# A change to a kernel

A Trainium2 kernel in Tile for eight cores. Each change is traced through the code before it is run; then its result is given, and at the end why.

## The inputs

From the reference program:

~~~python
kernel_name = 'mk_conv_seq_d1_conv_nchw256_07e6e9'
_drawn_inputs = setup_float32
def setup_float32(seed: int = 0):
    np.random.seed(seed)
    _w = jnp.asarray
    def _rec_inputs():
        import jax
        import jax.numpy as jnp
        _gk = jax.random.key(0)
        x = -0.0002422 + 1 * jax.random.normal(jax.random.fold_in(_gk, 1), (64, 256, 64, 25), jnp.float32)
        return x
    x = _rec_inputs()
    def _L0_conv_setup():
        import jax, jax.numpy as jnp
        import numpy as np
        PSP_SIZES = (1, 4, 8, 16)
        def conv1x1(x, w, b):
            return jnp.einsum('bctv,oc->botv', x, w) + b[None, :, None, None]
        def psp(feats):
            n, c, t, v = feats.shape
            f = feats.reshape(n * v, c, t)
            outs = []
            for s in PSP_SIZES:
                p = f.reshape(n * v, c, s, t // s).mean(axis=-1)
                outs.append(p.reshape(n, c, s * v))
            return jnp.concatenate(outs, axis=-1)
        key = jax.random.key(0)
        ks = jax.random.split(key, 8)
        B, C, T, V = (64, 256, 64, 25)
        C2 = C // 2
        std = 0.02
        return {'x': jax.random.normal(ks[0], (B, C, T, V), dtype=jnp.float32), 'g_w': jax.random.normal(ks[1], (C2, C), dtype=jnp.float32) * std, 'g_b': jnp.zeros((C2,), dtype=jnp.float32), 'theta_w': jax.random.normal(ks[2], (C2, C), dtype=jnp.float32) * std, 'theta_b': jnp.zeros((C2,), dtype=jnp.float32), 'W_w': jax.random.normal(ks[3], (C, C2), dtype=jnp.float32) * std, 'W_b': jnp.zeros((C,), dtype=jnp.float32), 'bn_gamma': jnp.ones((C,), dtype=jnp.float32), 'bn_beta': jnp.zeros((C,), dtype=jnp.float32), 'bn_mean': jnp.zeros((C,), dtype=jnp.float32), 'bn_var': jnp.ones((C,), dtype=jnp.float32)}
    _L0_conv_all = _L0_conv_setup()
    _L0_conv_in = {k: v for k, v in _L0_conv_all.items() if k in ('g_w', 'g_b', 'theta_w', 'theta_b', 'W_w', 'W_b', 'bn_gamma', 'bn_beta', 'bn_mean', 'bn_var', )}
    del _L0_conv_all
    return {
        "x": x,
        "L0_conv_g_w": _L0_conv_in["g_w"],
        "L0_conv_g_b": _L0_conv_in["g_b"],
        "L0_conv_theta_w": _L0_conv_in["theta_w"],
        "L0_conv_theta_b": _L0_conv_in["theta_b"],
        "L0_conv_W_w": _L0_conv_in["W_w"],
        "L0_conv_W_b": _L0_conv_in["W_b"],
        "L0_conv_bn_gamma": _L0_conv_in["bn_gamma"],
        "L0_conv_bn_beta": _L0_conv_in["bn_beta"],
        "L0_conv_bn_mean": _L0_conv_in["bn_mean"],
        "L0_conv_bn_var": _L0_conv_in["bn_var"],
    }
def setup_float32(seed=0):
    import zlib
    import numpy as np
    out = dict(_drawn_inputs(seed))
    spreads = {'L0_conv_g_b': (0.0, 0.8),
     'L0_conv_theta_b': (0.0, 0.1),
     'L0_conv_W_b': (0.0, 0.1),
     'L0_conv_bn_gamma': (1.0, 0.2),
     'L0_conv_bn_beta': (0.0, 0.1),
     'L0_conv_bn_mean': (0.0, 0.1),
     'L0_conv_bn_var': (1.0, 0.2)}
    factors = {'L0_conv_g_w': 8.0, 'L0_conv_theta_w': 8.0, 'L0_conv_W_w': 8.0}
    for name, (base, spread) in spreads.items():
        noise = np.random.default_rng([zlib.crc32(name.encode()), seed]).standard_normal(out[name].shape)
        drawn = base * np.exp(spread * noise) if base else spread * noise
        out[name] = jnp.asarray(drawn.astype(out[name].dtype))
    for name, factor in factors.items():
        out[name] = (out[name] * factor).astype(out[name].dtype)
    return out
def setup_inputs():
    return {k: jnp.asarray(v).astype(jnp.bfloat16) for k, v in setup_float32(0).items()}
~~~

## The kernel

This version passes the check below.

~~~python
import concourse.tile as tile
from concourse import mybir, bass, masks
from concourse.libnrt import CoreAddress, get_dma_mask_from_physical, logical_to_physical_core_id
BF = mybir.dt.bfloat16
F32 = mybir.dt.float32
ET = mybir.EngineType
ACTF = mybir.ActivationFunctionType
ALU = mybir.AluOpType
AX = mybir.AxisListType
P = 128
NB = 8
N = 1600
H = 800
Q = 400
NS = 2
ST = 6
def build(NB, R, off, flex=True):
    ops = {}
    def op(key, engs, deps, pr, acq=None, rel=None, t0=0.0):
        ops[key] = dict(key=key, engs=engs, deps=deps, pr=pr, acq=acq, rel=rel, t0=t0)
    A, D, G, E = "A", "D", "G", "P"
    MM = 0.205
    for b in range(NB):
        B = b * R - (off['s0'] if b == 0 else 0) - (off['s1'] if b == 1 else 0)
        x0 = [4.4, 5.4] if b == 0 else [7.0 + 2.45 * b] * 2
        for h in range(2):
            op(("th", b, h), {E: 4 * MM}, [("tw",)] if b == 0 else ([("f", b - 1, 11 if b == 1 else off["gth"])] + ([("f", b - 2, 11)] if b > 1 else [])), B + off["th"] + h, acq=("th", b, h), t0=x0[h])
            op(("the", b, h), {A: .81, D: .96} if flex else {A: .81}, [("th", b, h)], B + off["th"] + h + .5, rel=("th", b, h), t0=(6.5 if b == 0 else 0))
        if b == 0:
            for h in range(2):
                op(("g", b, h), {E: 4 * MM}, [("gw",)], B + off["pp"] + h, acq=("g", b, h), t0=x0[h])
                op(("s4", b, h), {D: .9}, [("g", b, h)], B + off["pp"] + h + .5, rel=("g", b, h))
            op(("ph4", b), {A: .52}, [("s4", b, 0), ("s4", b, 1)], B + off["pp"] + 2, t0=6.5)
        else:
            for k in range(2):
                for i in range(3):
                    op(("x4", b, k, i), {G: 1.0 if i == 2 else 1.16}, ([("x4", b, k, i - 1)] if i else ([("x4", b, 0, 2)] if k else ([("f", b - 1, off["gx"]), ("x4", b - 1, 1, 2)] if b > 1 else [("ph4", 0)]))) + ([("pp", b - 1)] if b > 1 and i == 2 else []), B + off["x4"] + k + .3 * i, t0=x0[1])
            op(("pp", b), {E: 2 * MM}, [("x4", b, 1, 2), ("x4", b, 0, 2)], B + off["pp"], acq=("pp", b))
            op(("ph4", b), {A: .48, D: .5} if flex else {A: .48}, [("pp", b)] + [("f", b - 2, 11), ("pg", b - 2)] if b > 1 else [("pp", b)], B + off["pp"] + .5, rel=("pp", b))
        psd = [.56, .67, .39, .42, .27, .20, .25]
        for i in range(7):
            op(("ps", b, i), {G: psd[i]}, [("ph4", b)] if i == 0 else [("ps", b, {1: 0, 2: 0, 3: 2, 4: 2, 5: 4, 6: 5}[i])] + ([("f", b - 2, 11), ("pg", b - 2)] if b > 1 else []) + ([("ps", b - 1, 6)] if b and i == 0 else []), B + off["ps"] + .3 * i)
        op(("pg", b), {E: .45}, [("ps", b, i) for i in range(7)], B + off["pg"], acq=("pg", b))
        op(("gt", b), {D: .47}, [("pg", b)] + ([("gs", b - 2, 1, 0), ("gs", b - 2, 1, 1)] if b > 1 else []), B + off["pg"] + .5, rel=("pg", b))
        for u in range(12):
            t, h = divmod(u, 2)
            dp = [("the", b, h), ("ph4", b)] + ([("ps", b, 1)] if t >= 3 else []) + ([("ps", b, 3), ("ps", b, 6)] if t >= 4 else [])
            if u: dp.append(("f", b, u - 1))
            op(("f", b, u), {E: 2 * MM}, dp, B + off["f"] + u * off["fs"], acq=("f", b, u))
            op(("m", b, u), {D: .9}, [("f", b, u)], B + off["f"] + u * off["fs"] + .1)
            op(("x", b, u), {A: .905}, [("m", b, u)] + ([("y", b - 2, h, t)] if b > 1 else []), B + off["f"] + u * off["fs"] + .2, rel=("f", b, u))
        for gi, (t0, t1) in enumerate(((0, 4), (4, 6))):
            o = B + off["st%d" % gi]
            n = (b, gi)
            us = range(2 * t0, 2 * t1)
            fast = b in (0, NB - 1) and gi == 1
            C = D if fast else G
            op(("mt",) + n, {D: .15}, [("m", b, u) for u in us] + ([("gs", b - 2, gi, 0), ("gs", b - 2, gi, 1)] if b > 1 else []), o)
            op(("d",) + n, {C: .2}, [("mt",) + n], o)
            op(("w",) + n, {A: .1}, [("d",) + n], o)
            op(("q",) + n, {C: .2}, [("w",) + n] + [("x", b, u) for u in us], o)
            op(("zt",) + n, {C: .2}, [("q",) + n], o)
            op(("rz",) + n, {D: .11}, [("zt",) + n], o)
            op(("rr",) + n, {C: .2}, [("rz",) + n], o)
            for h in range(2):
                op(("gs", b, gi, h), {D: .34} if fast and h == 0 else {G: .99 if gi == 0 else .57}, [("rr",) + n, ("gt", b)] + ([("y", b - 1, h, t1 - 1)] if b else []), o + .1 * h)
        for h in range(2):
            for t in range(6):
                op(("y", b, h, t), {E: 2 * MM}, [("gs", b, 0 if t < 4 else 1, h), ("x", b, 2 * t + h)] + ([("y", b, h, t - 1)] if t else []), B + off["y"] + h + .1 * t, acq=("y", b, h) if t == 0 else None)
            op(("ym", b, h), {D: .9}, [("y", b, h, 5)], B + off["y"] + 1 + h)
            op(("yx", b, h), {A: .905}, [("ym", b, h)] + ([("z", b - 1, h, 0), ("z", b - 1, h, 1)] if b else []), B + off["y"] + 1.1 + h, rel=("y", b, h))
        o = B + off["z"]
        op(("yt", b), {D: .15}, [("ym", b, 0), ("ym", b, 1)], o)
        op(("yw", b), {A: .1}, [("yt", b)], o)
        op(("yq", b), {D: .2}, [("yw", b), ("yx", b, 0), ("yx", b, 1)], o)
        op(("yr", b), {D: .32}, [("yq", b)], o)
        for h in range(2):
            op(("wr", b, h), {D: .2}, [("yr", b)] + ([("ct",)] if b == 0 else [("z", b - 1, h, 0), ("z", b - 1, h, 1)]), o + .1)
            for k in range(2):
                if b in (0, NB - 1):
                    op(("zd", b, h, k), {E: 2 * MM}, [("ct",)] + [("y", b, hh, 5) for hh in range(2)], o + .2 + h + .1 * k, acq=("z", b, h, k))
                    op(("z", b, h, k), {E: 2 * MM}, [("zd", b, h, k), ("wr", b, h), ("yx", b, h)], o + .2 + h + .1 * k)
                else:
                    op(("z", b, h, k), {E: 4 * MM}, [("wr", b, h), ("yx", b, h)], o + .2 + h + .1 * k, acq=("z", b, h, k))
                op(("ze", b, h, k), {A: .81, D: .96}, [("z", b, h, k)], o + .3 + h + .1 * k, rel=("z", b, h, k))
        op(("send", b), {G: .7}, [("ze", b, h, k) for h in range(2) for k in range(2)], o + 2)
        if b + 2 < NB:
            op(("cred", b), {G: .5}, [("send", b + 1)], B + off["f"] + 100, t0=0)
            ops[("cred", b)]["delay"] = off["cred"]
    op(("tw",), {D: .2}, [], -100, t0=4.2)
    op(("gw",), {D: .2}, [], -100, t0=5.1)
    op(("c1",), {G: 3.5}, [], 8, t0=9)
    op(("ctp",), {E: .42}, [("c1",)], 9, acq=("ct",))
    op(("ct",), {D: .2}, [("ctp",)], 9, rel=("ct",))
    return ops
def plan(ops, nslots=4, reserve=1, fmax=3, win=.15, thr=2):
    LAT = {("P", "D"): .2, ("P", "A"): .2, ("P", "G"): .2}
    succ = {k: [] for k in ops}
    nd = {}
    ready = {}
    for k, o in ops.items():
        o["deps"] = list(dict.fromkeys(o["deps"]))
        nd[k] = len(o["deps"])
        for d in o["deps"]:
            succ[d].append(k)
        ready[k] = {e: o["t0"] for e in o["engs"]}
    avail = {k: None for k in ops if nd[k] == 0}
    free = {e: 0.0 for e in "PADG"}
    slots = {i: 0.0 for i in range(nslots)}
    held = {}
    out = []
    while avail:
        best = None
        nfreeF = sum(1 for k in held if k[0] == "f")
        cand = []
        for k in avail:
            o = ops[k]
            for e in o["engs"]:
                st = max(free[e], ready[k][e])
                if o["acq"]:
                    if not slots: continue
                    if k[0] == "f" and (nfreeF >= fmax or len(slots) < reserve + 1): continue
                    st = max(st, min(slots.values()))
                cand.append((st, o["pr"], k, e))
        st0 = min(c[0] for c in cand)
        st, pr, k, e = min(((max(c[0], st0), c[1], c[2], c[3], c[0]) for c in cand if c[0] <= st0 + 1e-9), key=lambda c: c[1])[:4]
        o = ops[k]
        alts = [c for c in cand if c[3] == e and c[1] < pr - thr and c[0] < st + win and not (ops[c[2]]["acq"])]
        if alts:
            st, pr, k, e = min(alts, key=lambda c: c[1]); o = ops[k]
        en = st + o["engs"][e]
        free[e] = en
        sl = None
        if o["acq"]:
            sl = min(slots, key=lambda i: slots[i])
            del slots[sl]
            held[o["acq"]] = sl
        if o["rel"]:
            s = held.pop(o["rel"])
            slots[s] = en + .06
        del avail[k]
        out.append((st, en, e, k, sl))
        for d in succ[k]:
            nd[d] -= 1
            for e2 in ready[d]:
                l = LAT.get((e, e2), .12) if e2 != e else (0.0 if e == "P" else .1 if e in "G" else 0.06)
                ready[d][e2] = max(ready[d][e2], en + l + ops[d].get("delay", 0))
            if nd[d] == 0:
                avail[d] = None
    assert len(out) == len(ops), len(out)
    out.sort(key=lambda r: r[0])
    return out
OFF = {'th': -9.4, 'x4': -10.33, 'pp': -7.69, 'ps': 1.73, 'pg': -4.16, 'f': -3.61, 'fs': 1.27, 'st0': 5.77, 'st1': 6.62, 'y': 18.44, 'z': 19.26, 'cred': 9, 's0': 0.19, 's1': -0.85, 'gth': 7, 'gx': 2, 'win': 0.15, 'thr': 0, 'R': 16.56, 'rs': 0, 'fm': 2}
def sched():
    ops = build(NB, OFF["R"], OFF)
    order = plan(ops, 4, OFF["rs"], OFF["fm"], OFF["win"], OFF["thr"])
    took, held = {}, []
    for t0, t1, e, key, sl in order:
        if ops[key]["acq"]:
            took[ops[key]["acq"]] = sl, t0
        if ops[key]["rel"]:
            held.append(took.pop(ops[key]["rel"]) + (t1 + 0.1,))
    return order, held
def input_shard_spec():
    return {"x": (("core_a", "core_b", "hbm"), None, None, None)}
def _peer(arm, rank):
    lg = arm.logical - arm.logical % 8 + rank
    ph = logical_to_physical_core_id(lg, arm.node_id_4)
    return ph, CoreAddress.from_physical(ph)
def kernel(tc, ins, outs):
    nc = tc.nc
    out = outs[0]
    pre = "L0_conv_"
    xv = ins["x"][:].rearrange("b (k p) t v -> b p k (t v)", p=P)
    ov = out[:].rearrange("b (k p) t v -> b p k (t v)", p=P)
    import contextlib
    with contextlib.ExitStack() as es:
        pool = lambda name, bufs: es.enter_context(tc.sbuf_pool(name=name, bufs=bufs))
        cst = pool("cst", 1)
        rp = pool("recvp", 1)
        wk = pool("wk", 1)
        psp = es.enter_context(tc.psum_pool(name="psp", bufs=1))
        recv = [rp.tile([P, 7, 2, N], BF, name=f"recv{i}") for i in range(NS)]
        xt = [rp.tile([P, 2, N], BF, name=f"x{b}") for b in range(NB)]
        ps = [psp.tile([P, 2, 512], F32, name=f"ps{i}") for i in range(4)]
        two = lambda shape, dt, n: [wk.tile(shape, dt, name=f"{n}{i}") for i in range(2)]
        es.enter_context(tc.manual_schedule())
        for h in range(2):
            nc.sync.dma_start(out=xt[0][:, :, h * H:(h + 1) * H], in_=xv[0][:, :, h * H:(h + 1) * H])
        gw = cst.tile([P, 256], BF, name="gw")
        tw = cst.tile([P, 256], BF, name="tw")
        ww = cst.tile([P, 2, P], BF, name="ww")
        vec = cst.tile([P, 12], BF, name="vec")
        vf = cst.tile([P, 12], F32, name="vf")
        nc.scalar.dma_start(out=tw[:], in_=ins[pre + "theta_w"][:])
        nc.scalar.dma_start(out=gw[:], in_=ins[pre + "g_w"][:])
        cols = {}
        c = 0
        for nm in ("theta_b", "g_b"):
            nc.gpsimd.dma_start(out=vf[:, c:c + 1], in_=ins[pre + nm][:].rearrange("(p o) -> p o", o=1))
            cols[nm] = c
            c += 1
        ident = cst.tile([P, P], BF, name="ident")
        masks.make_identity(nc, ident[:])
        nc.sync.dma_start(out=ww[:], in_=ins[pre + "W_w"][:].rearrange("(k p) c -> p k c", p=P))
        for nm in ("W_b", "bn_gamma", "bn_beta", "bn_mean", "bn_var"):
            nc.sync.dma_start(out=vec[:, c:c + 2], in_=ins[pre + nm][:].rearrange("(k p) -> p k", p=P),
                              allow_slow_non_contiguous=True)
            cols[nm] = c
            c += 2
        for b in range(1, NB):
            nc.sync.dma_start(out=xt[b][:], in_=xv[b])
        V = lambda nm, n=2: vf[:, cols[nm]:cols[nm] + n]
        tb = V("theta_b", 1)
        gb = V("g_b", 1)
        gwT = cst.tile([P, 2, P], BF, name="gwT")
        twT = cst.tile([P, 2, P], BF, name="twT")
        wT = cst.tile([P, 256], BF, name="wT")
        wsc = cst.tile([P, 2, P], BF, name="wsc")
        diag = cst.tile([P, 2, P], BF, name="diag")
        ve = cst.tile([P, 2], F32, name="ve")
        half = cst.tile([P, 2], F32, name="half")
        inv = cst.tile([P, 2], F32, name="inv")
        scl = cst.tile([P, 2], F32, name="scl")
        zb = cst.tile([P, 2], F32, name="zb")
        warm = cst.tile([P, 1], F32, name="warm")
        wz = cst.tile([P, 128], BF, name="wz")
        nc.vector.memset(wz[:], 0.0)
        nc.vector.memset(half[:], -0.5)
        nc.scalar.activation(warm[:], half[:, 0:1], ACTF.Exp)
        phis = two([P, ST * P], BF, "phi")
        for t in phis:
            nc.vector.memset(t[:, 725:], 0.0)
        def spin(n, i):
            for _ in range(n):
                nc.tensor.matmul(ps[i][:, 1, 400:512], wz[:, :P], wz[:, :112], start=True, stop=True)
        for _ in range(32):
            nc.tensor.matmul(ps[3][:, 0, :P], wz[:, :P], wz[:], start=True, stop=True)
        f32v = lambda i: ps[i][:, :, :Q]
        bfv = lambda i, t: ps[i][:, 0].bitcast(BF)[:, :t * P].rearrange("p (t q) -> p t q", t=t)
        v2 = lambda ap: ap.rearrange("p (j q) -> p j q", j=2)
        act = nc.scalar
        dve = nc.vector
        gp = nc.gpsimd
        mm = nc.tensor.matmul
        th = two([P, 2, H], BF, "th")
        gT = two([P, ST, P], BF, "gT")
        E = two([P, ST, 2, H], BF, "E")
        x4 = wk.tile([P, 2, Q], BF, name="x4")
        ta = wk.tile([P, Q], F32, name="ta")
        tb2 = wk.tile([P, Q], F32, name="tb2")
        s8 = wk.tile([P, 200], F32, name="s8")
        s16 = wk.tile([P, 100], F32, name="s16")
        s32 = wk.tile([P, 50], F32, name="s32")
        s64 = wk.tile([P, 25], F32, name="s64")
        gs = wk.tile([P, 2, ST, P], BF, name="gs")
        Ey = wk.tile([P, 2, H], BF, name="Ey")
        wr = wk.tile([P, 2, 256], BF, name="wr")
        nm = wk.tile([P, NB, ST, 2], F32, name="nm")
        zs = wk.tile([P, NB, ST, 2], F32, name="zs")
        nmy = wk.tile([P, NB, 2], F32, name="nmy")
        zy = wk.tile([P, NB, 2], F32, name="zy")
        st = {n: two([P, ST] + ([2] if n in "dwqr" else []), F32, "st" + n) for n in "mdwqzur"}
        sy = {n: two([P, 2 if n in "wqr" else 1], F32, "sy" + n) for n in "mwqzur"}
        slot = {}
        def run(key, e, sl, cc):
            k0, b, a = key[0], key[1] if len(key) > 1 else None, key[2:]
            eng = {"A": act, "D": dve, "G": gp}.get(e)
            if k0 in ("tw", "gw"):
                src, dst = (tw, twT) if k0 == "tw" else (gw, gwT)
                i = 0 if k0 == "tw" else 1
                pt = bfv(i, 2)
                for k in range(2):
                    nc.tensor.transpose(pt[:, k], src[:, k * P:(k + 1) * P], ident[:])
                dve.tensor_copy(dst[:], pt)
            elif k0 == "c1":
                gp.tensor_copy(vf[:, 2:], vec[:, 2:])
                gp.tensor_scalar(ve[:], V("bn_var"), 1e-5, None, ALU.add)
                gp.tensor_tensor(inv[:], ve[:], half[:], ALU.pow)
                gp.tensor_tensor(scl[:], inv[:], V("bn_gamma"), ALU.mult)
                gp.tensor_tensor(zb[:], V("W_b"), V("bn_mean"), ALU.subtract)
                gp.tensor_tensor(zb[:], zb[:], scl[:], ALU.mult)
                gp.tensor_tensor(zb[:], zb[:], V("bn_beta"), ALU.add)
                for k in range(2):
                    sb = scl[:, k:k + 1].to_broadcast([P, P])
                    gp.tensor_tensor(wsc[:, k], ww[:, k], sb, ALU.mult)
                    gp.tensor_tensor(diag[:, k], ident[:], sb, ALU.mult)
            elif k0 == "ctp":
                slot[("ct",)] = sl
                for k in range(2):
                    nc.tensor.transpose(bfv(sl, 2)[:, k], wsc[:, k], ident[:])
            elif k0 == "ct":
                dve.tensor_copy(v2(wT[:]), bfv(slot[key], 2))
            elif k0 in ("th", "g"):
                h, = a
                slot[key] = sl
                w = twT if k0 == "th" else gwT
                for k in range(2):
                    for j in range(2):
                        mm(ps[sl][:, j, :Q], w[:, k], xt[b][:, k, h * H + j * Q:h * H + (j + 1) * Q],
                           start=(k == 0), stop=(k == 1))
            elif k0 == "the":
                src, dst = f32v(slot[("th", b) + a]), v2(th[b % 2][:, a[0]])
                if e == "A":
                    act.activation(dst, src, ACTF.Identity, bias=tb)
                else:
                    dve.tensor_scalar(dst, src, tb, None, ALU.add)
            elif k0 == "s4":
                h, = a
                dve.tensor_reduce(v2(ta[:, h * 200:(h + 1) * 200]),
                                  f32v(slot[("g", b, h)]).rearrange("p j (q f) -> p j q f", f=4), AX.X, ALU.add)
            elif k0 == "x4":
                k, i = a
                xr = xt[b][:, k].rearrange("p (q f) -> p q f", f=4)
                if i == 0:
                    gp.tensor_tensor(ta[:], xr[:, :, 0], xr[:, :, 1], ALU.add)
                elif i == 1:
                    gp.tensor_tensor(tb2[:], xr[:, :, 2], xr[:, :, 3], ALU.add)
                else:
                    gp.tensor_tensor(x4[:, k], ta[:], tb2[:], ALU.add)
            elif k0 == "pp":
                slot[key] = sl
                for k in range(2):
                    mm(ps[sl][:, 0, :Q], gwT[:, k], x4[:, k], start=(k == 0), stop=(k == 1))
            elif k0 == "ph4":
                src = ta[:] if b == 0 else ps[slot[("pp", b)]][:, 0, :Q]
                dst = phis[b % 2][:, 0:400]
                if e == "A":
                    act.activation(dst, src, ACTF.Identity, bias=gb, scale=0.25)
                else:
                    dve.tensor_scalar(dst, src, 0.25, gb, ALU.mult, ALU.add)
            elif k0 == "ps":
                phi = phis[b % 2]
                r = lambda ap: ap.rearrange("p (q f) -> p q f", f=2)
                add = lambda o, i: gp.tensor_tensor(o, r(i)[:, :, 0], r(i)[:, :, 1], ALU.add)
                i, = a
                if i == 0:
                    add(s8[:], phi[:, 0:400])
                elif i == 1:
                    gp.tensor_scalar(phi[:, 400:600], s8[:], 0.5, None, ALU.mult)
                elif i == 2:
                    add(s16[:], s8[:])
                elif i == 3:
                    gp.tensor_scalar(phi[:, 600:700], s16[:], 0.25, None, ALU.mult)
                elif i == 4:
                    add(s32[:], s16[:])
                elif i == 5:
                    add(s64[:], s32[:])
                else:
                    gp.tensor_scalar(phi[:, 700:725], s64[:], 1.0 / 16, None, ALU.mult)
            elif k0 == "pg":
                slot[key] = sl
                for t in range(ST):
                    nc.tensor.transpose(bfv(sl, ST)[:, t], phis[b % 2][:, t * P:(t + 1) * P], ident[:])
            elif k0 == "gt":
                dve.tensor_copy(gT[b % 2][:], bfv(slot[("pg", b)], ST))
            elif k0 == "f":
                slot[key] = sl
                t, h = divmod(a[0], 2)
                for j in range(2):
                    mm(ps[sl][:, j, :Q], phis[b % 2][:, t * P:(t + 1) * P], th[b % 2][:, h, j * Q:(j + 1) * Q],
                       start=True, stop=True)
            elif k0 == "m":
                t, h = divmod(a[0], 2)
                dve.tensor_reduce(nm[:, b, t, h:h + 1], f32v(slot[("f", b) + a]), AX.XY, ALU.max, negate=True)
            elif k0 == "x":
                t, h = divmod(a[0], 2)
                act.activation(v2(E[b % 2][:, t, h]), f32v(slot[("f", b) + a]), ACTF.Exp,
                               bias=nm[:, b, t, h:h + 1], accum_out=zs[:, b, t, h:h + 1])
            elif k0 in ("mt", "d", "w", "q", "zt", "rz", "rr"):
                t0, t1 = ((0, 4), (4, 6))[a[0]]
                g = t1 - t0
                T = {n: st[n][b % 2][:, t0:t1] for n in st}
                nmv, zsv = nm[:, b, t0:t1], zs[:, b, t0:t1]
                bc = lambda ap: ap.unsqueeze(2).to_broadcast([P, g, 2])
                if k0 == "mt":
                    dve.tensor_tensor(T["m"], nmv[:, :, 0], nmv[:, :, 1], ALU.min)
                elif k0 == "d":
                    eng.tensor_tensor(T["d"], bc(T["m"]), nmv, ALU.subtract)
                elif k0 == "w":
                    act.activation(T["w"], T["d"], ACTF.Exp)
                elif k0 == "q":
                    eng.tensor_tensor(T["q"], T["w"], zsv, ALU.mult)
                elif k0 == "zt":
                    eng.tensor_tensor(T["z"], T["q"][:, :, 0], T["q"][:, :, 1], ALU.add)
                elif k0 == "rz":
                    dve.reciprocal(T["u"], T["z"])
                else:
                    eng.tensor_tensor(T["r"], T["w"], bc(T["u"]), ALU.mult)
            elif k0 == "gs":
                gi, h = a
                t0, t1 = ((0, 4), (4, 6))[gi]
                eng.tensor_tensor(gs[:, h, t0:t1], gT[b % 2][:, t0:t1],
                                  st["r"][b % 2][:, t0:t1, h:h + 1].to_broadcast([P, t1 - t0, P]), ALU.mult)
            elif k0 == "y":
                h, t = a
                if t == 0:
                    slot[("y", b, h)] = sl
                for j in range(2):
                    mm(ps[slot[("y", b, h)]][:, j, :Q], gs[:, h, t], E[b % 2][:, t, h, j * Q:(j + 1) * Q],
                       start=(t == 0), stop=(t == ST - 1))
            elif k0 == "ym":
                h, = a
                dve.tensor_reduce(nmy[:, b, h:h + 1], f32v(slot[("y", b, h)]), AX.XY, ALU.max, negate=True)
            elif k0 == "yx":
                h, = a
                act.activation(v2(Ey[:, h]), f32v(slot[("y", b, h)]), ACTF.Exp,
                               bias=nmy[:, b, h:h + 1], accum_out=zy[:, b, h:h + 1])
            elif k0 in ("yt", "yw", "yq", "yr"):
                T = {n: sy[n][b % 2][:] for n in sy}
                if k0 == "yt":
                    dve.tensor_tensor(T["m"], nmy[:, b, 0:1], nmy[:, b, 1:2], ALU.min)
                elif k0 == "yw":
                    act.activation(T["w"], nmy[:, b], ACTF.Exp, scale=-1.0, bias=T["m"])
                elif k0 == "yq":
                    dve.tensor_tensor_reduce(T["q"], T["w"], zy[:, b], 1.0, 0.0, ALU.mult, ALU.add, T["z"])
                else:
                    dve.reciprocal(T["u"], T["z"])
                    dve.tensor_scalar(T["r"], T["w"], T["u"], None, ALU.mult)
            elif k0 == "wr":
                h, = a
                dve.tensor_scalar(wr[:, h], wT[:], sy["r"][b % 2][:, h:h + 1], None, ALU.mult)
            elif k0 in ("zd", "z"):
                h, k = a
                if sl is not None:
                    slot[("z",) + key[1:]] = sl
                i = slot[("z",) + key[1:]]
                if sl is not None:
                    for j in range(2):
                        mm(ps[i][:, j, :Q], diag[:, k], xt[b][:, k, h * H + j * Q:h * H + (j + 1) * Q], start=True, stop=False)
                if k0 == "z":
                    for j in range(2):
                        mm(ps[i][:, j, :Q], wr[:, h, k * P:(k + 1) * P], Ey[:, h, j * Q:(j + 1) * Q], start=False, stop=True)
            elif k0 == "ze":
                h, k = a
                src, dst = f32v(slot[("z", b, h, k)]), v2(xt[b][:, k, h * H:(h + 1) * H])
                if e == "A":
                    act.activation(dst, src, ACTF.Relu, bias=zb[:, k:k + 1])
                else:
                    dve.tensor_scalar(dst, src, zb[:, k:k + 1], 0.0, ALU.add, ALU.max)
            elif k0 == "send":
                send(b, cc)
            elif k0 == "cred":
                credits(b, cc)
            else:
                assert 0, key
        def credits(b, cc):
            if b + NS >= NB:
                return
            credit = cc.sems[7 * NS:]
            for arm in tc.SwitchCoreId([ET.Pool], n=128):
                if arm.logical % 8 == 0:
                    pl = b % NS
                    for s in range(1, 8):
                        ph, ca = _peer(arm, s)
                        m = get_dma_mask_from_physical(arm.pa.phys, ph)
                        cc.remote_sem_update(credit[pl], pid=ca.pnc, routing_id=ca.rid, dma_engine_mask=m & -m,
                                             release=[recv[pl][:, s - 1]])
        def send(b, cc):
            z = xt[b]
            data = cc.sems[:7 * NS]
            credit = cc.sems[7 * NS:]
            sl = b % NS
            for arm in tc.SwitchCoreId([ET.Pool, ET.SP], n=128):
                rank = arm.logical % 8
                me = arm.pa
                if rank == 0:
                    nc.sync.dma_start(out=ov[b], in_=z[:])
                    for s in range(1, 8):
                        ph, _ = _peer(arm, s)
                        tot = bin(get_dma_mask_from_physical(ph, me.phys)).count("1")
                        cc.wait_inc(data[sl * 7 + s - 1], tot, acquire=[recv[sl][:, s - 1]])
                        nc.sync.dma_start(out=ov[s * NB + b], in_=recv[sl][:, s - 1])
                else:
                    ph0, p0 = _peer(arm, 0)
                    m = get_dma_mask_from_physical(me.phys, ph0)
                    if b >= NS:
                        cc.wait_inc(credit[sl], 1, block_collective=True)
                    cc.remote_dma(recv[sl][:, rank - 1], z[:], remote_sem=data[sl * 7 + rank - 1],
                                  pid=p0.pnc, routing_id=p0.rid, dma_engine_mask=m)
        with tc.collective(replica_groups=[list(range(8))], sems=8 * NS, shared_outs=[r[:] for r in recv]) as cc:
            end = 0.0
            order, held = sched()
            for t0, t1, e, key, sl in order:
                if e == "P":
                    idle = [i for i in range(4) if not any(i == j and a < t0 and z > end for j, a, z in held)]
                    if t0 - end > 0.3 and end > 0 and idle:
                        spin(int((t0 - end - 0.15) / 0.075), idle[0])
                    end = t1
                run(key, e, sl, cc)
~~~

## The check

Each version is built for the chip and then run in the instruction-level simulator with its race detector on. The run must end, and the outputs must be finite and agree with the reference within bounds. A version can fail by a data race, a semaphore race, a deadlock, NaN or inf, wrong values, a read of memory that it has not written, or a refusal by the build. The simulator fills memory that was never written with NaN and refuses most reads of bytes that still belong to an earlier tile. Tile gives a tile its slot at its first write; tiles of one tag take their slots in the order in which the code first writes them, while other ready work may be reordered; a deadlock over slots is found when the kernel is built.

## Change 1, to the kernel above

~~~diff
--- before.py
+++ after.py
@@ -85,8 +85,9 @@
                 op(("ze", b, h, k), {A: .81, D: .96}, [("z", b, h, k)], o + .3 + h + .1 * k, rel=("z", b, h, k))
         op(("send", b), {G: .7}, [("ze", b, h, k) for h in range(2) for k in range(2)], o + 2)
         if b + 2 < NB:
-            op(("cred", b), {G: .5}, [("send", b + 1)], B + off["f"] + 100, t0=0)
-            ops[("cred", b)]["delay"] = off["cred"]
+            for i in range(2):
+                op(("cred", b, i), {G: .4}, [("send", b + i)], B + off["f"] + 100)
+                ops[("cred", b, i)]["delay"] = (13, 2.5)[i]
     op(("tw",), {D: .2}, [], -100, t0=4.2)
     op(("gw",), {D: .2}, [], -100, t0=5.1)
     op(("c1",), {G: 3.5}, [], 8, t0=9)
@@ -441,21 +442,20 @@
             elif k0 == "send":
                 send(b, cc)
             elif k0 == "cred":
-                credits(b, cc)
+                credits(b, a[0], cc)
             else:
                 assert 0, key
-        def credits(b, cc):
-            if b + NS >= NB:
-                return
-            credit = cc.sems[7 * NS:]
+        def credits(b, part, cc):
+            credit, mine = cc.sems[7 * NS:8 * NS], cc.sems[8 * NS]
+            pl = b % NS
             for arm in tc.SwitchCoreId([ET.Pool], n=128):
                 if arm.logical % 8 == 0:
-                    pl = b % NS
-                    for s in range(1, 8):
+                    who = ((1, 2, 3), (4, 5, 6, 7))[part]
+                    for s in who:
                         ph, ca = _peer(arm, s)
                         m = get_dma_mask_from_physical(arm.pa.phys, ph)
                         cc.remote_sem_update(credit[pl], pid=ca.pnc, routing_id=ca.rid, dma_engine_mask=m & -m,
-                                             release=[recv[pl][:, s - 1]])
+                                             local_sem=mine, release=[recv[pl][:, s - 1]])
         def send(b, cc):
             z = xt[b]
             data = cc.sems[:7 * NS]
@@ -465,12 +465,17 @@
                 rank = arm.logical % 8
                 me = arm.pa
                 if rank == 0:
-                    nc.sync.dma_start(out=ov[b], in_=z[:])
+                    if b == 0:
+                        nc.sync.dma_start(out=ov[b], in_=z[:])
+                    if b == NB - 1:
+                        cc.wait_inc(cc.sems[8 * NS], 7 * (NB - NS), block_collective=True)
                     for s in range(1, 8):
                         ph, _ = _peer(arm, s)
                         tot = bin(get_dma_mask_from_physical(ph, me.phys)).count("1")
                         cc.wait_inc(data[sl * 7 + s - 1], tot, acquire=[recv[sl][:, s - 1]])
                         nc.sync.dma_start(out=ov[s * NB + b], in_=recv[sl][:, s - 1])
+                    if b:
+                        nc.sync.dma_start(out=ov[b], in_=z[:])
                 else:
                     ph0, p0 = _peer(arm, 0)
                     m = get_dma_mask_from_physical(me.phys, ph0)
@@ -478,7 +483,7 @@
                         cc.wait_inc(credit[sl], 1, block_collective=True)
                     cc.remote_dma(recv[sl][:, rank - 1], z[:], remote_sem=data[sl * 7 + rank - 1],
                                   pid=p0.pnc, routing_id=p0.rid, dma_engine_mask=m)
-        with tc.collective(replica_groups=[list(range(8))], sems=8 * NS, shared_outs=[r[:] for r in recv]) as cc:
+        with tc.collective(replica_groups=[list(range(8))], sems=8 * NS + 1, shared_outs=[r[:] for r in recv]) as cc:
             end = 0.0
             order, held = sched()
             for t0, t1, e, key, sl in order:
~~~

### Trace

1. The diff, hunk by hunk.
- `build`: one op `("cred", b)` becomes `("cred", b, 0)` and `("cred", b, 1)`, with deps `send(b)` and `send(b+1)`, delays 13 and 2.5, each 0.4 on Pool.
- `run` and `credits`: a part index selects ranks 1-3 or 4-7. The early return goes. `local_sem=mine` is added, with `mine = cc.sems[16]`.
- `send`, rank 0: the store of `ov[b]` moves behind the seven receives for b>0. At b=7 a `wait_inc(cc.sems[16], 42, block_collective=True)` is added.
- `sems` goes from 16 to 17. No tile, pool, PSUM shape or tag changes.

2. Names and indices. With NS=2, `data = cc.sems[:14]`, indices 0 to 13. In `credits`, `credit = cc.sems[14:16]`, and `mine` is index 16, the last of 17. `send` keeps `credit = cc.sems[7 * NS:]`, which now has three members, but it is indexed only by `sl` in {0,1}. No index aliases `mine`. The key `("cred", b, i)` gives `a = (i,)` in `run`, so `credits(b, a[0], cc)` receives 0 or 1. No other op names a `cred` key in its deps, so the renamed keys leave no dangling `succ` entry.

3. Was the early return needed? It was `if b + NS >= NB: return`. The ops exist only under `if b + 2 < NB`, so b runs 0..5 and the return never fired. This closes at that guard.

4. Credit counts per receiver. Take b=0, pl=0: part 0 updates ranks 1, 2, 3 and part 1 updates 4, 5, 6, 7, which is each rank once on `credit[0]`. At b=2 each rank not 0 executes `cc.wait_inc(credit[sl], 1, block_collective=True)` once. A middle trip, b=3, pl=1, serves the wait at b=5. The last, b=5, pl=1, serves the wait at b=7. Each slot gets three credits (b=0,2,4 and b=1,3,5) and three waits (2,4,6 and 3,5,7). The mask `m & -m` has one bit, which matches the wait for 1.

5. Can two credits for one slot be outstanding, so that a wait is met by the wrong one? Credit b+2 to rank s is released by `release=[recv[pl][:, s - 1]]`, after the store from that slot. That store follows `wait_inc(data[...], tot, acquire=...)` for b+2, and that data is sent by rank s only after its wait on credit b. The chain is complete for each s separately, so splitting the ranks leaves it intact.

6. Is a slot overwritten before it has been read? For rank 2, b=0: the read is `nc.sync.dma_start(out=ov[16], in_=recv[0][:, 1])`, and the release on `recv[0][:, 1]` holds the update until that read is done. This requires `cred(0,0)` to be traced after `send(0)`, and the new dep `("send", b + i)` with i=0 gives exactly that. For part 1 the dep is `send(b+1)`, and consecutive sends are ordered through the z and y chains, so `send(b)` also precedes.

7. The opposite order: could `cred(b,i)` be planned after `send(b+2)`? Then the release would also cover the read of b+2, which waits for data that waits for this credit, a deadlock. No dependency forbids it; only the planner's timing does. The priority is `B + off["f"] + 100`, far behind every neighbouring Pool op, so a credit is placed only where Pool has a gap longer than `win` = 0.15.

8. Pool load per middle batch: x4 2*(1.16+1.16+1.0)=6.64; ps 2.76; d, q, zt, rr in two groups 1.6; gs 2*0.99+2*0.57=3.12; send 0.7; credits 0.8. The sum is 15.62 against a period of about 16.56, with 0.94 of slack. It was 15.32 with one credit of 0.5.
The old window ran from `send(b+1)+9` to `send(b+2)`, about 7.5. The new part 1 window runs from `send(b+1)+2.5`, about 14, and contains the old one. Part 0 runs from `send(b)+13` to `send(b)+33`, about 20.
Each op is shorter (0.4), so gaps that served before should serve now. At the tail `cred(5,1)` has no x4 of a batch 8 to compete with. This is strong but not a proof, since the plan cannot be evaluated fully by hand.

9. Does an earlier blocking credit on rank 0's Pool create a cycle? `cred(b,0)` may stall Pool until ranks 1-3 have delivered b. Their delivery needs credits of b-2, part 0, issued two batches earlier, and their own compute, which waits on nothing from rank 0 but credits. Part 1 of b-2 becomes ready at `send(b-1)+2.5`, well before `send(b)+13`, and has the smaller priority value on a tie. SP on rank 0 takes s in order 1..7; the reads for s=1..3 come before the waits for 4..7. No cycle follows.

10. The moved store. For b=1..7, `ov[b]` is issued on SP after the seven receives. Its source `xt[b]` is a tile of its own per batch, and after the `ze` writes nothing rewrites it. Rows `ov[b]` (0..7) and `ov[s*8+b]` (8..63) are disjoint. Every output row is still written, b=0 by the first branch and the rest by `if b:`. The delay cannot block a sender: no credit names `ov[b]`, and although batch b+1's stores queue behind it on SP, its source is written by rank 0's own `ze` ops.

11. The new semaphore. `mine` is raised locally once per update if one engine bit gives one step, as the remote side counts. The total is 6 batches times 7 ranks = 42, and the wait at b=7 is `7 * (NB - NS)` = 42. Only the full sum meets it, so completion order among updates does not matter. It needs every credit traced before `send(7)`; the latest is `cred(5,1)`, ready at `send(6)+2.5`, as in step 8. Could the wait itself block? The updates need slot reads through b=5 only, which precede b=7 on SP. Whether `local_sem` on `remote_sem_update` has further conditions is outside the printed lines, and the Trainium skill does not say.

12. Planner side effects. Credits hold no PSUM slot (`acq` is None), so `slots` is unaffected directly; shifted Pool times re-derive `held`, and `spin` still writes only where no interval overlaps. Slot starvation in `plan` would need a new cyclic hold, and the deps among slot users are unchanged.

13. Weighing. Counts, indices and orders close. The riskiest access is a sender's refill of `recv[pl]` under the earlier part 0 credit, closed by `release=[recv[pl][:, s - 1]]` together with the dep on `send(b)`. The residual risk is a credit planned after `send(b+2)`, or an unseen rule on `local_sem`. The forecast is a pass.

Verdict before the run: it passes the check (chance of passing: 77 in 100).

### Result

The version passed the check.

## Why change 1 passed

A near version failed with a semaphore race:

~~~text
concourse.bass_interp.WorkerRaceCondition: Worker process crashed during simulation: 1 (exit code 1)
Worker 1 raised bass_rust.SemaphoreRace: SP (I-27233) waits for semaphore $117 collective_16_88 >= 3, which can be met by Pool (I-1028) (incremented it to 1), Pool (I-1029) (incremented it to 2), Pool (I-1030) (incremented it to 3) and also by Pool (I-2365) (incremented it to 12), Pool (I-2366) (incremented it to 13), Pool (I-2367) (incremented it to 14): on hardware the wait may pass after either.
~~~

From that version to this one:

~~~diff
--- before.py
+++ after.py
@@ -457,5 +457,4 @@
                         cc.remote_sem_update(credit[pl], pid=ca.pnc, routing_id=ca.rid, dma_engine_mask=m & -m,
                                              local_sem=mine, release=[recv[pl][:, s - 1]])
-                    cc.wait_inc(mine, len(who), acquire_for_writing=[recv[pl][:, s - 1] for s in who])
         def send(b, cc):
             z = xt[b]
@@ -469,4 +468,6 @@
                     if b == 0:
                         nc.sync.dma_start(out=ov[b], in_=z[:])
+                    if b == NB - 1:
+                        cc.wait_inc(cc.sems[8 * NS], 7 * (NB - NS), block_collective=True)
                     for s in range(1, 8):
                         ph, _ = _peer(arm, s)
~~~

The easiest place to break was the new semaphore `mine`. All 42 updates on rank 0 raise this one counter: 6 batches, 7 ranks each.

The near version declared a partial count after each part, `cc.wait_inc(mine, len(who), acquire_for_writing=...)`. Such a declaration holds no engine; later local writes of the named `recv` slices wait for it. The message shows the wait on SP, for >= 3, the first part's count. Meanwhile Pool goes on incrementing. The message says so: SP's wait for >= 3 can be met by the increments to 1, 2, 3 and also by those to 12, 13, 14. Nothing makes these updates to 12, 13, 14 follow that wait or the increments that it counted.

The passing version announces one count on `mine`: `cc.wait_inc(cc.sems[8 * NS], 7 * (NB - NS), block_collective=True)`. It equals the full total, 7 * 6 = 42, so no subset of increments can meet it and no update comes after it. With that argument it also runs as a Pool wait.

The deciding rule comes from the message: a wait must not be reachable through increments that it did not count and that are ordered neither after the wait nor after the increments that it counted. Refill of `recv` stays guarded by `release=[recv[pl][:, s - 1]]` and by the credit wait of each sending rank.

On a chip. No chip run of this version is shown, and a pass in the simulator leaves that open.

The trace in hindsight. The forecast was right. Step 11 decided it: 42 equals the whole total and "Only the full sum meets it". Its condition of one count per update is supported by the message, where each named Pool update adds 1.

Step 6 is false in "consecutive sends are ordered through the z and y chains": no dependency of `("send", b + 1)` names `("send", b)`, and those chains do not contain `send`; only planned times and priorities order the two.

Steps 7 and 8 rested on an unevaluated plan, and step 11 left conditions on `local_sem` open. The pass settles for this plan, in the simulator, that no credit deadlock occurs and that `local_sem` is accepted there. Step 13 ranked the refill of `recv` as riskiest, whereas the near run failed on `mine`.

To carry over. When several remote updates share one local semaphore, check that each increment which an announced count leaves out is ordered after the wait or after the increments that it counted: a single wait for the full total leaves none out, while partial waits that hold no issuing engine can be met by later updates that are ordered after neither.
